# A change to a kernel

A Trainium2 kernel in raw Bass. Each change is traced through the code before it is run; then its result is given, and at the end why.

## The inputs

The reference program's inputs, by name, type and shape:

~~~text
x: float32 [64, 32, 128]
cond_1024: float32 [64, 128]
L0_cond_Wx: float32 [128, 128]
L0_cond_Wh: float32 [128, 128]
L0_cond_b: float32 [128]
L0_ffn_ws1: float32 [128, 128]
L0_ffn_bs1: float32 [128]
L0_ffn_ws2: float32 [128, 128]
L0_ffn_bs2: float32 [128]
L0_ffn_We1: float32 [31, 128, 128]
L0_ffn_Be1: float32 [31, 128]
L0_ffn_We2: float32 [31, 128, 128]
L0_ffn_Be2: float32 [31, 128]
L0_ffn_Wr: float32 [128, 31]
L0_ffn_br: float32 [31]
L1_cond_gate_w: float32 [384, 4]
L1_cond_gate_b: float32 [4]
L1_cond_time_w: float32 [128, 8]
L1_cond_time_b: float32 [8]
L1_cond_ew1: float32 [4, 128, 512]
L1_cond_eb1: float32 [4, 512]
L1_cond_ew2: float32 [4, 512, 128]
L1_cond_eb2: float32 [4, 128]
L1_cond_sw1: float32 [128, 512]
L1_cond_sb1: float32 [512]
L1_cond_sw2: float32 [512, 128]
L1_cond_sb2: float32 [128]
L1_ffn_gate_w: float32 [8, 128]
L1_ffn_w1: float32 [8, 128, 512]
L1_ffn_b1: float32 [8, 512]
L1_ffn_w2: float32 [8, 512, 128]
L1_ffn_b2: float32 [8, 128]
~~~

## The kernel

This version passes the check below. Parts that the changes do not touch are left out, as marked.

~~~python
from contextlib import ExitStack
import concourse.bass as bass
from concourse import mybir
ACT = mybir.ActivationFunctionType
ALU = mybir.AluOpType
AX = mybir.AxisListType.X
F32 = mybir.dt.float32
F32R = mybir.dt.float32r
BF16 = mybir.dt.bfloat16
I32 = mybir.dt.int32
U32 = mybir.dt.uint32
B, T, D = 64, 32, 128
NT = B * T
P = 128
# ... lines 15 to 18 left out
E0, K0 = 31, 3
N0 = E0 + 1
EC, KC = 4, 2
NC_ = EC + 1
EF, KF = 8, 2
FC = 4
H = FC * P
GW = 32
T_HEAD = T_WRIST = T // 3
# ... lines 28 to 30 left out
R_BC = R_B0 + N0
R_BF = R_BC + NC_ * FC
R_YC = R_BF + EF * FC
R_GF = R_YC + NC_
ROWS = R_GF + EF
# ... lines 36 to 39 left out
TR = 256
# ... lines 41 to 43 left out
NT0 = E0 + DYN0
ROWS0 = E0 * STR0 + TR
XR0 = 12
# ... lines 47 to 56 left out
SEEN = {0: (0, NT), 1: (0, NT), 2: None, 3: (T_HEAD * B, NT), 4: (0, NT)}
def y_bank(u):
    return (0, SQ)[u] if u < 2 else (u + 1) % 2
def columns(e, q):
    a, b = q * C0, (q + 1) * C0
    if e == 2:
        lo, hi = T_HEAD * B, (T_HEAD + T_WRIST) * B
        spans = [(a, min(b, lo)), (max(a, hi), b)]
    else:
        lo, hi = SEEN[e]
# ... lines 67 to 70 left out
UNITS = [(0, q, 0, C0) for q in ORDER]
# ... lines 72 to 75 left out
GROUPS = [(4 * q, 4, max(u for u in range(NU) if UNITS[u][1] == q)) for q in range(Q1 - 1)]
# ... lines 77 to 82 left out
def cast_by_vector(u, f):
    return f == FC - 1 and u % 2 == 0
N_CAST = [sum(cast_by_vector(u, f) for u in range(n // FC + 1) for f in range(FC if u < n // FC else n % FC + 1))
          for n in range(ITEMS)]
def adds_upto(u):
# ... lines 88 to 103 stand in the diff
    with ctx:
        TOP = 207 * KB
        base = (nc.sbuf_base + 63) // 64 * 64
        ctx.enter_context(nc.sbuf_tensor("arena", [P, TOP // 4], F32))
        def at(name, offset, shape, dt):
            return nc.alloc_sbuf_tensor_at(name, shape, dt, offset=base + offset)
        free = [190 * KB + 896]
        def sb(name, shape, dt):
            size = 1
            for n in shape[1:]:
                size *= n
            size *= 2 if dt == BF16 else 4
            t = at(name, free[0], shape, dt)
            free[0] += (size + 31) // 32 * 32
            assert free[0] <= TOP, (name, free[0])
            return t
        def sem(name):
# ... lines 121 to 140 stand in the diff
        wc1 = at("wc1", 64 * KB, [P, NC_, 2, H], F32R)
        wc2 = at("wc2", 84 * KB, [P, NC_, 2, H], F32R)
        rawc1 = at("rawc1", 64 * KB, [P, NC_, 2, H], F32)
        rawc2 = at("rawc2", 84 * KB, [P, NC_, 2, H], F32)
        b2diag = at("b2diag", 0, [P, TILES, D], F32)
        xtok = at("xtok", 114 * KB, [P, 2, 4, D], F32)
        hid0 = at("hid0", 109 * KB, [P, 3, C0], F32)
        yg0 = at("yg0", 129 * KB, [P, 3, C0], F32)
# ... lines 149 to 155 stand in the diff
        xr_b = at("xr_b", 24 * KB, [P, XR0 // 2, 2, D], F32)
        yr = at("yr", 167 * KB, [P, 4, 2, D], F32)
        hr = at("hr", 171 * KB, [P, 3, TR], F32)
        xs0 = at("xs0", 175 * KB, [P, 3, TR], F32)
        w1d0 = at("w1d0", 187 * KB, [P, 2, D], F32)
# ... lines 161 to 167 stand in the diff
        empty9 = at("empty9", 104 * KB, [P, S1, ROW], F32)
        nat = at("nat", 182 * KB, [P, TILES, D], F32)
        stage = at("stage", 182 * KB, [P, TILES, ROW], F32)
# ... lines 171 to 188 left out
        cols = sb("cols", [P, ROWS], F32)
# ... lines 190 to 255 left out
        cnt = sb("cnt", [P, EF], F32)
        below = sb("below", [P, P], BF16)
# ... lines 258 to 278 stand in the diff
        xd = nc.dram_tensor("xd", (ROWS0, D), F32, kind="Internal").ap()
        yd = nc.dram_tensor("yd", (NT0 * TR, D), F32, kind="Internal").ap()
        disp = nc.dram_tensor("disp", (RANKS * S1, ROW), F32, kind="Internal").ap()
        out2 = nc.dram_tensor("out2_d", (NT, D), F32, kind="Internal").ap()
        disp_rs = disp.rearrange("(r s) c -> r s c", s=S1)
        disp_k = disp.rearrange("(k p s) c -> k p (s c)", p=P, s=S1)
        out_rows = out.rearrange("b t d -> (b t) d")
# ... lines 286 to 296 left out
        s_g0a = [sem(f"s_g0a{p}") for p in range(2)]
        s_yst = [sem(f"s_yst{k}") for k in range(4)]
# ... lines 299 to 306 stand in the diff
        s_sum = sem("s_sum")
# ... lines 308 to 334 left out
        s_v = sem("s_v")
# ... lines 336 to 367 left out
        s_exc = sem("s_exc")
# ... lines 369 to 375 stand in the diff
        s_gatp = sem("s_gatp")
# ... lines 377 to 385 left out
        s_idx = sem("s_idx")
# ... lines 387 to 402 stand in the diff
        out_v = out.rearrange("b (i s) d -> s b i d", s=2)
        out2_v = out2.rearrange("(b i s) d -> s b i d", b=B, s=2)
# ... lines 405 to 411 left out
        def multi(row, engine, most):
            return nc.values_load_multi_w_load_instructions(
                row, engines=[engine], min_val=0, max_val=most,
                skip_runtime_bounds_check_because="the tables hold every value below its limit")[1]
        def dense_gate(n):
            k = n - J0
            if n < N_A:
                return g0a[:, k // NG0 % 2, k % NG0, :]
# ... lines 420 to 427 stand in the diff
            added(eng, NTAU - 1)
            for k in parts:
                eng.dma_start(o1[:, 4 * k:4 * k + 4, :], out_p[:, 4 * k:4 * k + 4, :]).then_inc(s_yst[k], 16)
# ... lines 431 to 448 stand in the diff
                for s in range(2):
# ... lines 450 to 500 left out
            def load0(t):
                at_row = (t * STR0 if t < E0 else first_of0[t - E0])
                rows_of = xd[at_row:at_row + TR, :] if t < E0 else xd[bass.ds(at_row, TR), :]
# ... lines 504 to 517 left out
            for t in range(NT0):
                store0(t)
                if t + XR0 < NT0:
                    sp.wait_ge(s_tr, t + 1)
# ... lines 522 to 530 left out
                                     (ew2[e - 1] if e else sw2).rearrange("(c p) f -> p c f", p=P)).then_inc(s_wc2, 16)
# ... lines 532 to 548 stand in the diff
                    sp.dma_start(out_v[s, :, 4 * q:4 * q + 4, :],
                                 xtok[64 * s:64 * s + 64, q % 2, :, :]).then_inc(s_base[q % 2], 16)
            for k in range(2):
                sp.wait_ge(s_base[k], 64)
# ... lines 553 to 578 stand in the diff
                for s in range(2):
# ... lines 580 to 597 stand in the diff
            sp.wait_ge(s_fin, 64)
        @block.gpsimd
        def _(pool):
            G = nc.gpsimd
            G.memset(ident[:], 0.0).then_inc(s_zero, 1)
# ... lines 603 to 605 left out
            for table in (lg0, take8, lgc, lgf, take8c, take8f):
                G.memset(table[:], NEG).then_inc(s_const, 1)
            G.memset(gates[:, :, E0:N0], 1.0).then_inc(s_const, 1)
            made = [0]
            def link(ins):
                made[0] += 1
                ins.then_inc(s_pk, 1)
                pool.wait_ge(s_pk, made[0])
            link(G.iota(ci[:], pattern=[[1, 32]], base=0, channel_multiplier=0))
# ... lines 615 to 621 stand in the diff
            link(G.memset(ones_b[:], 1.0))
            link(G.affine_select(out=below[:], in_=ones_b[:], compare_op=ALU.is_gt, fill=0.0, base=0,
# ... lines 624 to 628 left out
            G.memset(empty9[:, :, D:D + 1].bitcast(I32), AWAY).then_inc(s_away, 1)
            pool.wait_ge(s_xp, TILES)
            G.memset(zero0[:], 0.0).then_inc(s_away, 1)
# ... lines 632 to 666 left out
            for i in range(T0):
                for k in range(K0):
                    G.indirect_dma_start(
                        out=ygat[:, i, k, :], out_offset=None, in_=yd,
                        in_offset=bass.IndirectOffsetOnAxis(ap=idxy[:, i, k:k + 1].bitcast(U32), axis=0),
                        bounds_check=NT0 * TR - 1, oob_is_err=False).then_inc(s_gath[i // 4], 16)
# ... lines 673 to 688 left out
            def send(most, ready):
                n = sent
                while n < len(to_send) and n < sent + most and to_send[n][0] < ready:
                    g, i, k = to_send[n]
                    if n == 0:
                        pool.wait_ge(s_fill, 16 * (E0 + 1 + N_PIECE))
# ... lines 695 to 701 left out
            for u in range(NU):
                if u == Q1 + 1:
# ... lines 704 to 724 stand in the diff
        def _(act):
            A = nc.scalar
            act.dma_start(wx[:], Wx).then_inc(s_rnnw, 16)
            act.dma_start(rb_c[:], rb.unsqueeze(1)).then_inc(s_rnnw, 16)
            act.wait_ge(s_cond, 2)
            nc.scalar.activation(silu_e[:], cond2[:], ACT.Exp, scale=-1.0).then_inc(s_silue, 1)
            def route_exp(q, cut, n, shifts):
                act.wait_ge(s_shift, shifts)
                nc.scalar.activation(ex[:, cut, 0:n], g_r1[:, cut, 0:n], ACT.Exp).then_inc(s_ex, 1)
            act.wait_ge(s_rnnw, 64)
            for t in range(T):
                act.wait_ge(s_step, t + 1)
                A.activation(h_f[:, t * B:(t + 1) * B], ps[:, t % 2, 0:B], ACT.Tanh,
                             bias=rb_c[:, 0:1]).then_inc(s_h, 1)
# ... lines 739 to 743 left out
            def item0(n):
# ... lines 745 to 751 left out
                A.activation(hid0[:, n % 3, :], bank(z_bank(n)), ACT.Gelu,
                             bias=cols[:, R_B0 + e:R_B0 + e + 1]).then_inc(s_hid0, 1)
            for n in range(N_A):
                item0(n)
            def wc_high(k):
                w, raw, e = (wc1, rawc1, k) if k < NC_ else (wc2, rawc2, k - NC_)
# ... lines 758 to 762 left out
            for t in range(NT0):
                act.wait_ge(s_m1, t + 1)
                if t < E0:
                    bias = cols[:, R_B0 + 1 + t:R_B0 + 2 + t]
                else:
                    act.wait_ge(s_w1d0, 2 * (t - E0) + 2)
                    bias = b1d0[:, (t - E0) % 2:(t - E0) % 2 + 1]
# ... lines 770 to 783 left out
            def tokens_out(g):
                i, n, _ = GROUPS[g]
# ... lines 786 to 788 left out
            for u in range(NU):
                e, q, lo, hi = UNITS[u]
                for f in range(FC):
                    n = FC * u + f
                    src = bank(4 + n % 4)[:, lo:hi]
                    bias = cols[:, R_BC + e * FC + f:R_BC + e * FC + f + 1]
# ... lines 795 to 800 left out
                    if not cast_by_vector(u, f):
                        if n >= RING:
                            act.wait_ge(s_y, n - RING + 1)
                        A.activation(hid_hi[:, n % RING, lo:hi], src, ACT.Gelu_apprx_tanh,
                                     bias=bias).then_inc(s_hia, 1)
# ... lines 806 to 811 left out
                    if n in (22, 25, 28, 31):
# ... lines 813 to 816 left out
                        A.activation(xtok[:, k % 2, :, :], bank(3).rearrange("p (i d) -> p i d", d=D),
                                     ACT.Copy).then_inc(s_xte, 1)
                    if n == 16:
                        act.wait_ge(s_lac, 1)
                        A.activation(la[:], ps[:, 2, 0:EC], ACT.Copy).then_inc(s_la, 1)
                    if n == 18:
                        act.wait_ge(s_shc, 1)
                        A.activation(ex_c[:], sh_c[:], ACT.Exp).then_inc(s_exc, 1)
                    if n == 22:
                        act.wait_ge(s_gcp, 1)
                        A.activation(gc_T[:].rearrange("p e b -> p (e b)"), ps[:, 2, 64:64 + EC * B],
                                     ACT.Copy).then_inc(s_gcT, 1)
# ... lines 829 to 833 left out
            A.activation(gat[:], stage[:, :, D + 1:ROW], ACT.Exp).then_inc(s_gexp, 1)
            for k in range(4):
# ... lines 836 to 885 stand in the diff
            chain = [0]
            def link(ins):
                chain[0] += 1
                ins.then_inc(s_v, 1)
                dve.wait_ge(s_v, chain[0])
# ... lines 891 to 901 left out
            V.tensor_tensor(silu2[:], cond2[:], silu_e[:], ALU.mult).then_inc(s_silu, 1)
# ... lines 903 to 1196 left out
            def evac(u):
                e, q, a, b = UNITS[u]
                bias = cols[:, R_YC + e:R_YC + e + 1]
                dve.wait_ge(s_y, FC * u + FC)
                if e == 0:
                    V.tensor_scalar(c_f[:, q * C0:(q + 1) * C0], bank(y_bank(u)), bias, None, ALU.add).then_inc(s_ev, 1)
# ... lines 1203 to 1205 left out
                V.scalar_tensor_tensor(yg[:, u % 2, a:b].rearrange("p (t b) -> p t b", b=B),
                                       bank(y_bank(u))[:, a:b].rearrange("p (t b) -> p t b", b=B), bias,
                                       gc_T[:, e - 1, :].unsqueeze(1).broadcast_to([P, (b - a) // B, B]),
                                       ALU.add, ALU.mult).then_inc(s_ev, 1)
            def own_add(u):
                _, q, a, b = UNITS[u]
                dve.wait_ge(s_ev, u + 1)
                add = V.tensor_tensor(c_f[:, q * C0 + a:q * C0 + b], c_f[:, q * C0 + a:q * C0 + b],
                                      yg[:, u % 2, a:b], ALU.add)
                if u in ENDS:
# ... lines 1216 to 1233 stand in the diff
                link(V.tensor_copy(lgf[:, 0:nt, 0:EF],
                                   ps[:, 2, 320:320 + nt * EF].rearrange("p (i e) -> p i e", e=EF)))
                for i in range(nt):
                    V.max(top8f[:, i, :], lgf[:, i, 0:EF]).then_inc(s_v, 1)
                    chain[0] += 1
                dve.wait_ge(s_v, chain[0])
                link(V.tensor_copy(take8f[:, 0:nt, 0:KF], top8f[:, 0:nt, 0:KF]))
                for i in range(nt):
                    V.match_replace(left_f[:, i, :], take8f[:, i, :], lgf[:, i, :], TAKEN).then_inc(s_v, 1)
                    chain[0] += 1
                dve.wait_ge(s_v, chain[0])
                V.tensor_tensor(taken_f[:, i0:i0 + nt, :], left_f[:, 0:nt, 0:EF], lgf[:, 0:nt, 0:EF],
                                ALU.not_equal).then_inc(s_tk, 1)
                V.tensor_tensor(stage[:, i0:i0 + nt, D + 1:ROW], lgf[:, 0:nt, 0:EF],
                                top8f[:, 0:nt, 0:1].broadcast_to([P, nt, EF]), ALU.subtract).then_inc(s_row, 1)
            def route1_places(g):
                i0, nt, _ = GROUPS[g]
# ... lines 1251 to 1256 left out
                V.tensor_reduce(pick[:, 0:nt, 0], slotv[:, 0:nt, :], AX, ALU.max).then_inc(s_v, 1)
                V.tensor_reduce(pick[:, 0:nt, 1], slotv[:, 0:nt, :], AX, ALU.add).then_inc(s_v, 1)
                chain[0] += 2
                dve.wait_ge(s_v, chain[0])
                link(V.tensor_tensor(pick[:, 0:nt, 1], pick[:, 0:nt, 1], pick[:, 0:nt, 0], ALU.subtract))
                V.tensor_scalar(idx[:, i0:i0 + nt, :], pick[:, 0:nt, :], -1.0, None, ALU.add).then_inc(s_idx, 1)
                link(V.tensor_tensor(cnt[:], cnt[:], ranks[:, nt, :], ALU.add))
                V.scalar_tensor_tensor(run9[:], ranks[:, nt, :], float(S1), run9[:],
# ... lines 1265 to 1273 stand in the diff
                link(V.tensor_tensor(t_past[:], cf[0:1, 0:DYN].unsqueeze(2).broadcast_to([1, DYN, EF]),
                                     t_end[:].unsqueeze(1).broadcast_to([1, DYN, EF]), ALU.is_ge))
                link(V.tensor_reduce(t_e[:], t_past[:], AX, ALU.add))
# ... lines 1277 to 1283 stand in the diff
                dve.wait_ge(s_gexp, 1)
                link(V.tensor_reduce(gsum[:], gat[:], AX, ALU.add))
                link(V.reciprocal(grec[:], gsum[:]))
                link(V.tensor_tensor(gat[:], gat[:], taken_f[:], ALU.mult))
                V.tensor_tensor(gat[:], gat[:], grec[:].unsqueeze(2).broadcast_to([P, TILES, EF]),
# ... lines 1289 to 1296 stand in the diff
                    n = FC * u + f
                    if cast_by_vector(u, f):
# ... lines 1299 to 1301 left out
                    lo(n, a, b)
                    if f == FC - 1 and u:
# ... lines 1304 to 1311 stand in the diff
                        x1(2)
                        x1_lo(2)
# ... lines 1314 to 1333 left out
            route1_top(NG - 1)
# ... lines 1335 to 1395 stand in the diff
        def _(pe):
            M = nc.tensor
            def mm3(o, wts, src, start=True, stop=True):
                (wa, wb), (va, vb) = wts, src
                M.matmul(o, wa, va, start=start, stop=False, skip_group_check=True)
                M.matmul(o, wa, vb, start=False, stop=False, skip_group_check=True)
                return M.matmul(o, wb, va, start=False, stop=stop, skip_group_check=True)
            def x_tile(i):
# ... lines 1404 to 1407 left out
                M.transpose(ps[:, 4 + i % 2, 0:P], nat[:, i, :], ident[:]).then_inc(s_xp, 1)
# ... lines 1409 to 1412 left out
            M.transpose(ps[:, 6, 0:B], cond_n[:], ident[0:B, 0:B]).then_inc(s_condp, 1)
# ... lines 1414 to 1445 left out
            def ranks0(q):
# ... lines 1447 to 1451 left out
                M.matmul(to[:, 0:4, :], below[:], taken[:, 4 * q:4 * q + 4, 0:E0], start=True, stop=False,
                         skip_group_check=True)
# ... lines 1454 to 1614 left out
            def tokens(g):
                i0, nt, _ = GROUPS[g]
# ... lines 1617 to 1630 left out
            def ranks(g):
                i0, nt, _ = GROUPS[g]
# ... lines 1633 to 1693 left out
            M.transpose(ps[:, 2, 128:256], gat[:].rearrange("p i e -> p (i e)"), ident[:]).then_inc(s_gatp, 1)
            pe.wait_ge(s_b2, 16 * TILES)
            pe.wait_ge(s_gatT, 1)
            for k in range(4):
# ... lines 1698 to 1743 stand in the diff
            _, expert_of = nc.values_load_multi_w_load_instructions(
                tab[0:1, 1, 0:DYN], engines=[mybir.EngineType.PE], min_val=0, max_val=EF - 1,
# ... lines 1746 to 1755 stand in the diff
_INS = ['x', 'cond_1024', 'L0_cond_Wx', 'L0_cond_Wh', 'L0_cond_b', 'L0_ffn_ws1', 'L0_ffn_bs1', 'L0_ffn_ws2',
# ... lines 1757 to 1775 left out
~~~

## The check

Each version is built for the chip and then run in the instruction-level simulator with its race detector on. The run must end, and the outputs must be finite and agree with the reference within bounds. A version can fail by a data race, a semaphore race, a deadlock, NaN or inf, wrong values, a read of memory that it has not written, or a refusal by the build. The simulator fills memory that was never written with NaN and refuses most reads of bytes that still belong to an earlier tile.

## Change 1, to the kernel above

~~~diff
--- before.py
+++ after.py
@@ -88,16 +88,18 @@
     return sum(1 for a in ADDS if a <= u)
 S1 = EF + 1
 ROW = D + 1 + EF
-TS = 256
+TS = 128
 STATIC = EF
 DYN = NT * KF // TS - 1
 NTAU = STATIC + DYN
+NPAIR = (NTAU + 1) // 2
 RANKS = NT
+M1 = RANKS // TS - 1
 N_PIECE = RANKS // P
 AWAY = 1 << 20
 XR = 16
 KB = 1024
-WR = 4
+W1 = 4
 def build(nc, x, cond, Wx, Wh, rb, ws1, bs1, ws2, bs2, We1, Be1, We2, Be2, Wr, br,
           cgw, cgb, ctw, ctb, ew1, eb1, ew2, eb2, sw1, sb1, sw2, sb2, fgw, fw1, fb1, fw2, fb2, out):
     ctx = ExitStack()
@@ -121,20 +123,17 @@
             return ctx.enter_context(nc.semaphore(name))
         x_f = at("x_f", 0, [P, NT], F32)
         xrow_a = at("xrow_a", 96 * KB, [P, XR, 2, ROW], F32)
-        xrow_b = at("xrow_b", 8 * KB, [P, NTAU - XR, 2, ROW], F32)
+        xrow_b = at("xrow_b", 8 * KB, [P, NPAIR - XR, 2, ROW], F32)
         h_f = at("h_f", 8 * KB, [P, NT], F32)
         c_f = at("c_f", 8 * KB, [P, NT], F32)
-        w1d = at("w1d", 74 * KB, [P, 2, 2, H], F32R)
+        w1d = at("w1d", 74 * KB, [P, W1, H], F32)
         in_hi = at("in_hi", 16 * KB, [P, NT], F32R)
         in_lo = at("in_lo", 24 * KB, [P, NT], F32R)
-        hid2h = at("hid2h", 16 * KB, [P, FC, TS], F32R)
-        hid2l = at("hid2l", 20 * KB, [P, FC, TS], F32R)
-        xs_hl = at("xs_hl", 24 * KB, [P, 3, 2, TS], F32R)
+        xs1 = at("xs1", 24 * KB, [P, 3, 2 * TS], F32)
+        hid1 = at("hid1", 118 * KB, [P, 3, FC, 2 * TS], F32)
         raw1 = at("raw1", 135 * KB, [P, N0, D], F32)
         raw2 = at("raw2", 151 * KB, [P, N0, D], F32)
-        wf2 = at("wf2", 32 * KB, [P, EF, FC, 2, P], F32R)
-        rawf_a = at("rawf_a", 64 * KB, [P, 2, H], F32)
-        rawf_b = at("rawf_b", 84 * KB, [P, 2, H], F32)
+        wf2 = at("wf2", 32 * KB, [P, EF, FC, P], F32)
         yg = at("yg", 109 * KB, [P, 2, C0], F32)
         g0a = at("g0a", 64 * KB, [P, 2, NG0, C0], F32)
         g0c = at("g0c", 32 * KB, [P, 2, 2, C0], F32)
@@ -149,7 +148,7 @@
         hid = at("hid", 118 * KB, [P, 4, C0], F32)
         hid_hi = at("hid_hi", 126 * KB, [P, RING, C0], F32R)
         hid_lo = at("hid_lo", 138 * KB, [P, RING, C0], F32R)
-        wf1 = at("wf1", 150 * KB, [P, EF, 2, H], F32R)
+        wf1 = at("wf1", 150 * KB, [P, EF, H], F32)
         gates_T = at("gates_T", 167 * KB, [GW, NT], F32)
         stage0 = at("stage0", 84 * KB, [P, T0, D], F32)
         xr_a = at("xr_a", 16 * KB, [P, XR0 // 2, 2, D], F32)
@@ -161,7 +160,6 @@
         zero0 = at("zero0", 189 * KB, [P, 2, D], F32)
         ygat = at("ygat", 168 * KB, [P, T0, K0, D], F32)
         ysb = at("ysb", 82 * KB, [P, 3, 2, D], F32)
-        bsb = at("bsb", 85 * KB, [P, 2, 2, D], F32)
         o2 = at("o2", 88 * KB, [P, TILES, D], F32)
         obias = at("obias", 88 * KB, [P, TILES, D], F32)
         o1 = at("o1", 16 * KB, [P, TILES, D], F32)
@@ -258,21 +256,22 @@
         ones_b = sb("ones_b", [P, P], BF16)
         ci = sb("ci", [P, 32], I32)
         cf = sb("cf", [P, 32], F32)
-        kk = sb("kk", [P, EF - 1], F32)
+        kk = sb("kk", [P, M1], F32)
         upto = sb("upto", [P, EF, EF], F32)
+        t_more = at("t_more", 48 * KB, [1, EF, M1], F32)
         t_cmp = sb("t_cmp", [1, EF, EF], F32)
         t_m = sb("t_m", [1, EF], F32)
         t_end = sb("t_end", [1, EF], F32)
-        t_past = sb("t_past", [1, DYN, EF], F32)
-        t_pm = sb("t_pm", [1, DYN, EF], F32)
+        t_past = at("t_past", 49 * KB, [1, DYN, EF], F32)
+        t_pm = at("t_pm", 50 * KB, [1, DYN, EF], F32)
         t_e = sb("t_e", [1, DYN], F32)
         t_off = sb("t_off", [1, DYN], F32)
-        tab = sb("tab", [1, 2, 16], I32)
+        tab = sb("tab", [1, 2, 32], I32)
         exf = sb("exf", [P, 4, 2, EF], F32)
         ssum_f = sb("ssum_f", [P, 2], F32)
         rsum_f = sb("rsum_f", [P, 2], F32)
         g_f = sb("g_f", [P, 4, 2], F32)
-        b1d = sb("b1d", [P, 2, FC], F32)
+        b1d = sb("b1d", [P, W1, FC], F32)
         ps = ctx.enter_context(nc.psum_tensor("ps", [P, 8, 512], F32))
         bank = lambda n: ps[:, n, :]
         gt_d = nc.dram_tensor("gt_d", (GW, C0), F32, kind="Internal").ap()
@@ -299,8 +298,10 @@
         s_fill = sem("s_fill")
         s_base = [sem(f"s_base{p}") for p in range(2)]
         s_disp = sem("s_disp")
-        s_ld = [sem(f"s_ld{k}") for k in range(NTAU)]
-        s_w1d = [sem(f"s_w1d{k}") for k in range(2)]
+        s_ld = [sem(f"s_ld{k}") for k in range(NPAIR)]
+        s_w1d = [sem(f"s_w1d{k}") for k in range(W1)]
+        s_wf1 = sem("s_wf1")
+        s_wf2 = sem("s_wf2")
         s_sa = [sem(f"s_sa{k}") for k in range(2)]
         s_gath = s_sa + [s_disp]
         s_o2 = sem("s_o2")
@@ -369,7 +370,6 @@
         s_gc = sem("s_gc")
         s_gcp = sem("s_gcp")
         s_gcT = sem("s_gcT")
-        s_wfl = sem("s_wfl")
         s_b2z = sem("s_b2z")
         s_gexp = sem("s_gexp")
         s_gat = sem("s_gat")
@@ -387,16 +387,13 @@
         s_run = sem("s_run")
         s_tab = sem("s_tab")
         s_tr = sem("s_tr")
-        s_xhi = sem("s_xhi")
         s_xlo = sem("s_xlo")
         s_m1 = sem("s_m1")
         s_ra = sem("s_ra")
         s_rb = sem("s_rb")
-        s_hl = sem("s_hl")
         s_exf = sem("s_exf")
         s_g = sem("s_g")
         s_m2 = sem("s_m2")
-        s_bs = sem("s_bs")
         s_yev = sem("s_yev")
         block = ctx.enter_context(nc.Block())
         x_v = x.rearrange("b (i s) d -> s b i d", s=2)
@@ -420,8 +417,14 @@
             return g0c[:, (k - NA) // 2 % 2, (k - NA) % 2, :]
         def by_act(n):
             return n + 1 - N_CAST[n]
-        def added(eng, t):
-            eng.wait_ge(s_sa[t % 2], 16 * 4 * K0 + 32 * (t // 2 + 1))
+        def added(eng, h):
+            eng.wait_ge(s_sa[h % 2], 16 * 4 * K0 + 16 * (h // 2 + 1))
+        def two(t):
+            return [(a, 2 * t + a) for a in range(2) if 2 * t + a < NTAU]
+        def rows_in(t):
+            return 16 if 2 * t < STATIC else 16 * len(two(t))
+        def loaded(t):
+            return rows_in(t) + (16 * (NT0 // XR0) if t < XR0 else 0)
         def xrow(t):
             return xrow_a[:, t, :, :] if t < XR else xrow_b[:, t - XR, :, :]
         def merge(eng, parts):
@@ -431,18 +434,12 @@
             for k in parts:
                 eng.wait_ge(s_sum, k + 1)
                 eng.dma_start(out_p[:, 4 * k:4 * k + 4, :], o1[:, 4 * k:4 * k + 4, :]).then_inc(s_fin, 16)
-        def hid_at(t, f):
-            return hid[:, 2 * (t % 2) + f // 2, TS * (f % 2):TS * (f % 2) + TS]
-        def hid_pair(t, h):
-            return hid[:, 2 * (t % 2) + h, :]
-        def split_at(t, f, hi):
-            if t % 3 == 2:
-                return (hid2h if hi else hid2l)[:, f, :]
-            return (hid_hi if hi else hid_lo)[:, 2 * (t % 3) + f // 2, TS * (f % 2):TS * (f % 2) + TS]
-        def split_pair(t, h, hi):
-            if t % 3 == 2:
-                return (hid2h if hi else hid2l)[:, 2 * h:2 * h + 2, :].rearrange("p a b -> p (a b)")
-            return (hid_hi if hi else hid_lo)[:, 2 * (t % 3) + h, :]
+        def hid_at(t, f, a):
+            return hid1[:, t % 3, f, TS * a:TS * a + TS]
+        def first_at(t, f, a):
+            return bank(2 + 2 * (t % 2) + f // 2)[:, 2 * TS * (f % 2) + TS * a:2 * TS * (f % 2) + TS * a + TS]
+        def out_at(a):
+            return bank(6 + a)[:, 0:P]
         @block.sync
         def _(sp):
             def quarter(q):
@@ -532,17 +529,10 @@
             for k in range(2, (E0 - NA + 1) // 2):
                 sp.wait_ge(s_hg0, NA + 2 * k - 2)
                 gates_c(k)
-            def wf_load(k):
-                e, layer = k // 2, k % 2
-                dst = (rawf_a, rawf_b)[k % WR // 2][:, k % 2, :]
-                if layer == 0:
-                    sp.dma_start(dst, fw1[e]).then_inc(s_yst[k % WR], 16)
-                else:
-                    sp.dma_start(dst.rearrange("p (c f) -> p c f", f=P),
-                                 fw2[e].rearrange("(c p) f -> p c f", p=P)).then_inc(s_yst[k % WR], 16)
             sp.wait_ge(s_y, 4 * FC)
-            for k in range(WR):
-                wf_load(k)
+            sp.dma_start(wf1[:], fw1.rearrange("e k f -> k e f")).then_inc(s_wf1, 16)
+            for e in range(EF):
+                sp.dma_start(wf2[:, e, :, :], fw2[e].rearrange("(c p) f -> p c f", p=P)).then_inc(s_wf2, 16)
             for q in range(Q1):
                 sp.wait_ge(s_xte, q + 1)
                 for s in range(2):
@@ -553,26 +543,26 @@
             sp.wait_ge(s_b2z, 1)
             for i in range(TILES):
                 sp.dma_start(b2diag[i * EF:(i + 1) * EF, i, :], fb2).then_inc(s_b2, 16)
-            for k in range(WR, 2 * EF):
-                sp.wait_ge(s_wfl, k - WR + 1)
-                wf_load(k)
             def load(t):
-                rows_of = disp_rs[0:TS, t, :] if t < STATIC else disp[bass.ds(first_of[t - STATIC], TS, step=S1), :]
-                sp.dma_start(xrow(t), rows_of.rearrange("(a p) c -> p a c", p=P)).then_inc(s_ld[t], 16)
-            def weights(t):
-                j = t - STATIC
+                if 2 * t < STATIC:
+                    sp.dma_start(xrow(t), disp_rs[0:TS, 2 * t:2 * t + 2, :]).then_inc(s_ld[t], 16)
+                    return
+                for a, h in two(t):
+                    sp.dma_start(xrow(t)[:, a, :], disp[bass.ds(first_of[h - STATIC], TS, step=S1), :]
+                                 ).then_inc(s_ld[t], 16)
+            def weights(j):
                 e = expert_of[j]
-                if j >= 2:
-                    sp.wait_ge(s_m1, NT0 + 2 * (t - 2) + 2)
-                    sp.wait_ge(s_rb, t - 1)
+                t = (STATIC + j) // 2
+                if j >= W1:
+                    sp.wait_ge(s_m1, NT0 + 2 * (t - W1 // 2) + 2)
+                    sp.wait_ge(s_rb, t - W1 // 2 + 1)
                 else:
-                    sp.wait_ge(s_wfl, 2 * EF)
-                sp.dma_start(w1d[:, j % 2, :, :].bitcast(F32),
-                             wf1[:, bass.ds(e, 1), :, :].rearrange("p o a b -> p (o a) b").bitcast(F32)
-                             ).then_inc(s_w1d[j % 2], 16)
-                sp.dma_start(b1d[:, j % 2, :], cols[:, bass.ds(e * FC + R_BF, FC)]).then_inc(s_w1d[j % 2], 16)
+                    sp.wait_ge(s_wf1, 16)
+                sp.dma_start(w1d[:, j % W1, :], wf1[:, bass.ds(e, 1), :].rearrange("p o f -> p (o f)")
+                             ).then_inc(s_w1d[j % W1], 16)
+                sp.dma_start(b1d[:, j % W1, :], cols[:, bass.ds(e * FC + R_BF, FC)]).then_inc(s_w1d[j % W1], 16)
             sp.wait_ge(s_disp, 16 * (T0 * K0 + 4 * K0 + TILES * KF))
-            for t in range(STATIC):
+            for t in range(STATIC // 2):
                 load(t)
             for k in range(4):
                 sp.wait_ge(s_ob, k + 1)
@@ -580,18 +570,15 @@
                     sp.dma_start(out2_v[s, :, 4 * k:4 * k + 4, :],
                                  obias[64 * s:64 * s + 64, 4 * k:4 * k + 4, :]).then_inc(s_base2, 16)
             sp.wait_ge(s_tab, 5)
-            _, first_of = nc.values_load_multi_w_load_instructions(
-                tab[0:1, 0, 0:DYN], engines=[mybir.EngineType.SP], min_val=0, max_val=(RANKS - TS) * S1 + EF,
-                skip_runtime_bounds_check_because="tables() holds every value below its limit")
-            _, expert_of = nc.values_load_multi_w_load_instructions(
-                tab[0:1, 1, 0:DYN], engines=[mybir.EngineType.SP], min_val=0, max_val=EF - 1,
-                skip_runtime_bounds_check_because="tables() holds every value below its limit")
-            weights(STATIC)
-            weights(STATIC + 1)
-            for t in range(STATIC, NTAU):
+            expert_of = multi(tab[0:1, 1, 0:W1], mybir.EngineType.SP, EF - 1)
+            for j in range(W1):
+                weights(j)
+            first_of = multi(tab[0:1, 0, 0:DYN], mybir.EngineType.SP, (RANKS - TS) * S1 + EF)
+            for t in range(STATIC // 2, NPAIR):
                 load(t)
-            for t in range(STATIC + 2, NTAU):
-                weights(t)
+            expert_of += multi(tab[0:1, 1, W1:DYN], mybir.EngineType.SP, EF - 1)
+            for j in range(W1, DYN):
+                weights(j)
             added(sp, NTAU - 2)
             sp.dma_start(o2[:], out2.rearrange("(p r) d -> p r d", r=TILES)).then_inc(s_o2, 16)
             merge(sp, (0, 2))
@@ -615,7 +602,7 @@
             link(G.tensor_copy(cf[:], ci[:]))
             link(G.tensor_copy(run9[:], cf[:, 1:EF + 1]))
             link(G.memset(cnt[:], 0.0))
-            link(G.tensor_scalar(kk[:], cf[:, 1:EF], float(TS), None, ALU.mult))
+            link(G.tensor_scalar(kk[:], cf[:, 1:M1 + 1], float(TS), None, ALU.mult))
             link(G.memset(upto[:], 1.0))
             link(G.affine_select(out=upto[:], in_=upto[:], compare_op=ALU.is_ge, fill=0.0, base=0,
                                  pattern=[[1, EF], [-1, EF]], channel_multiplier=0))
@@ -704,21 +691,20 @@
                     biases()
                 sent = send(2 if u < NU - 4 else 3, sum(1 for g in range(NG) if ENDS[g] + 4 <= u))
             sent = send(len(to_send), NG)
-            for t in range(NTAU):
-                pool.wait_ge(s_yev, 2 * t + 2)
-                if t == 0:
+            for h in range(NTAU):
+                pool.wait_ge(s_yev, h + 1)
+                if h == 0:
                     for k in range(2):
                         pool.wait_ge(s_base[k], 64)
-                if t == 1:
+                if h == 1:
                     pool.wait_ge(s_base2, 16 * 8)
-                if t >= 2:
-                    added(pool, t - 2)
-                for a in range(2):
-                    G.indirect_dma_start(
-                        out=(out_rows, out2)[t % 2],
-                        out_offset=bass.IndirectOffsetOnAxis(ap=xrow(t)[:, a, D:D + 1].bitcast(U32), axis=0),
-                        in_=ysb[:, t % 3, a, :], in_offset=None, bounds_check=NT - 1, oob_is_err=False,
-                        compute_op=ALU.add).then_inc(s_sa[t % 2], 16)
+                if h >= 2:
+                    added(pool, h - 2)
+                G.indirect_dma_start(
+                    out=(out_rows, out2)[h % 2],
+                    out_offset=bass.IndirectOffsetOnAxis(ap=xrow(h // 2)[:, h % 2, D:D + 1].bitcast(U32), axis=0),
+                    in_=ysb[:, h // 2 % 3, h % 2, :], in_offset=None, bounds_check=NT - 1, oob_is_err=False,
+                    compute_op=ALU.add).then_inc(s_sa[h % 2], 16)
             added(pool, NTAU - 1)
             added(pool, NTAU - 2)
         @block.scalar
@@ -836,50 +822,33 @@
                 act.wait_ge(s_obp, k + 1)
                 A.activation(obias[:, 4 * k:4 * k + 4, :].rearrange("p i d -> p (i d)"), bank(4 + k),
                              ACT.Copy).then_inc(s_ob, 1)
-            def split_x(t):
-                act.wait_ge(s_tr, NT0 + t + 1)
-                if t >= 3:
-                    act.wait_ge(s_m1, NT0 + 2 * (t - 3) + 2)
-                A.activation(xs_hl[:, t % 3, 0, :], bank(t % 2)[:, 0:TS], ACT.Copy).then_inc(s_xhi, 1)
             def exps(t):
+                act.wait_ge(s_ld[t], loaded(t))
                 if t >= 4:
-                    act.wait_ge(s_g, t - 3)
-                A.activation(exf[:, t % 4, :, :], xrow(t)[:, :, D + 1:ROW], ACT.Exp).then_inc(s_exf, 1)
+                    act.wait_ge(s_g, 2 * (t - 3))
+                n = len(two(t))
+                A.activation(exf[:, t % 4, 0:n, :], xrow(t)[:, 0:n, D + 1:ROW], ACT.Exp).then_inc(s_exf, 1)
             for t in range(2):
-                split_x(t)
                 exps(t)
-            for t in range(NTAU + 2):
-                if t >= 2:
-                    k = t - 2
-                    act.wait_ge(s_g, k + 1)
-                    for a in range(2):
-                        act.wait_ge(s_m2, 2 * k + a + 1)
-                        if k >= 2:
-                            act.wait_ge(s_yev, 2 * (k - 2) + a + 1)
-                        A.activation(bsb[:, k % 2, a, :], bank(6 + a)[:, P:2 * P], ACT.Copy,
-                                     scale=g_f[:, k % 4, a:a + 1]).then_inc(s_bs, 1)
-                if t < NTAU:
-                    if t >= 2:
-                        act.wait_ge(s_hl, t - 1)
-                    for h in range(2):
-                        act.wait_ge(s_m1, NT0 + 2 * t + h + 1)
-                        if t >= STATIC and h == 0:
-                            act.wait_ge(s_w1d[(t - STATIC) % 2], 32 * ((t - STATIC) // 2 + 1))
-                        for to_hi in range(1 + h):
-                            if to_hi and t >= 3:
-                                act.wait_ge(s_m2, 2 * (t - 3) + 2)
-                            for f in (2 * h, 2 * h + 1):
-                                if t < STATIC:
-                                    bias = cols[:, R_BF + t * FC + f:R_BF + t * FC + f + 1]
-                                else:
-                                    bias = b1d[:, (t - STATIC) % 2, f:f + 1]
-                                op = A.activation(split_at(t, f, True) if to_hi else hid_at(t, f),
-                                                  bank(2 + 2 * (t % 2) + h)[:, TS * (f % 2):TS * (f % 2) + TS],
-                                                  ACT.Relu, bias=bias)
-                        op.then_inc((s_ra, s_rb)[h], 1)
-                        if h == 0 and t + 2 < NTAU:
-                            split_x(t + 2)
-                            exps(t + 2)
+            for t in range(NPAIR):
+                for f in range(FC):
+                    if f % 2 == 0:
+                        act.wait_ge(s_m1, NT0 + 2 * t + f // 2 + 1)
+                    if t >= 3 and f == 0:
+                        act.wait_ge(s_m2, 2 * (t - 3) + 2)
+                    for a, h in two(t):
+                        if h < STATIC:
+                            bias = cols[:, R_BF + h * FC + f:R_BF + h * FC + f + 1]
+                        else:
+                            j = h - STATIC
+                            if f == 0:
+                                act.wait_ge(s_w1d[j % W1], 32 * (j // W1 + 1))
+                            bias = b1d[:, j % W1, f:f + 1]
+                        op = A.activation(hid_at(t, f, a), first_at(t, f, a), ACT.Relu, bias=bias)
+                    if f % 2:
+                        op.then_inc((s_ra, s_rb)[f // 2], 1)
+                    if f == 1 and t + 2 < NPAIR:
+                        exps(t + 2)
             merge(act, (1, 3))
         @block.vector
         def _(dve):
@@ -1216,18 +1185,6 @@
                     add.then_inc(s_c, 1)
                 else:
                     link(add)
-            def wf_split(k):
-                e, layer = k // 2, k % 2
-                raw = (rawf_a, rawf_b)[k % WR // 2][:, k % 2, :]
-                hi, low = wf1[:, e, 0, :], wf1[:, e, 1, :]
-                if layer == 1:
-                    raw = raw.rearrange("p (c f) -> p c f", f=P)
-                    hi, low = wf2[:, e, :, 0, :], wf2[:, e, :, 1, :]
-                dve.wait_ge(s_yst[k % WR], 16 * (NT0 // 4 + k // WR + 1))
-                if k == 2 * (EF - 2):
-                    dve.wait_ge(s_fill, 16 * (E0 + 1 + N_PIECE))
-                link(V.tensor_copy(hi, raw))
-                V.tensor_tensor(low, raw, hi.bitcast(F32), ALU.subtract).then_inc(s_wfl, 1)
             def route1_top(g):
                 i0, nt, _ = GROUPS[g]
                 dve.wait_ge(s_lgf, g + 1)
@@ -1265,9 +1222,9 @@
                                        ALU.mult, ALU.add).then_inc(s_run, 1)
                 dve.wait_ge(s_run, SQ + g + 1)
             def tables():
-                link(V.tensor_tensor(t_cmp[:, :, 0:EF - 1], cnt[0:1, :].unsqueeze(2).broadcast_to([1, EF, EF - 1]),
-                                     kk[0:1, :].unsqueeze(1).broadcast_to([1, EF, EF - 1]), ALU.is_gt))
-                link(V.tensor_reduce(t_m[:], t_cmp[:, :, 0:EF - 1], AX, ALU.add))
+                link(V.tensor_tensor(t_more[:], cnt[0:1, :].unsqueeze(2).broadcast_to([1, EF, M1]),
+                                     kk[0:1, :].unsqueeze(1).broadcast_to([1, EF, M1]), ALU.is_gt))
+                link(V.tensor_reduce(t_m[:], t_more[:], AX, ALU.add))
                 link(V.tensor_tensor(t_cmp[:], upto[0:1, :, :], t_m[:].unsqueeze(1).broadcast_to([1, EF, EF]),
                                      ALU.mult))
                 link(V.tensor_reduce(t_end[:], t_cmp[:], AX, ALU.add))
@@ -1277,7 +1234,7 @@
                 link(V.tensor_tensor(t_pm[:], t_past[:], t_m[:].unsqueeze(1).broadcast_to([1, DYN, EF]), ALU.mult))
                 link(V.tensor_reduce(t_off[:], t_pm[:], AX, ALU.add))
                 link(V.tensor_tensor(t_off[:], cf[0:1, 1:DYN + 1], t_off[:], ALU.subtract))
-                link(V.tensor_scalar(t_off[:], t_off[:], float(RANKS // TS - 1), float(TS * S1), ALU.min, ALU.mult))
+                link(V.tensor_scalar(t_off[:], t_off[:], float(M1), float(TS * S1), ALU.min, ALU.mult))
                 V.tensor_tensor(tab[:, 0, 0:DYN], t_off[:], t_e[:], ALU.add).then_inc(s_tab, 1)
                 V.tensor_scalar(tab[:, 1, 0:DYN], t_e[:], float(EF - 1), None, ALU.min).then_inc(s_tab, 1)
             def gates_of_tokens():
@@ -1289,8 +1246,6 @@
                                 ALU.mult).then_inc(s_gat, 1)
                 dve.wait_ge(s_gatp, 1)
                 V.tensor_copy(gatT[:], ps[:, 2, 128:256]).then_inc(s_gatT, 1)
-            EARLY = 10
-            FIRST_WF = 6
             for u in range(NU):
                 e, q, a, b = UNITS[u]
                 for f in range(FC):
@@ -1304,8 +1259,6 @@
                         evac(u - 1)
                         if u - 1 >= Q1:
                             own_add(u - 1)
-                    if f == 1 and FIRST_WF <= u < FIRST_WF + EARLY:
-                        wf_split(u - FIRST_WF)
                     if n in (3, 4):
                         combine(1, n - 3)
                     if n == 5:
@@ -1335,61 +1288,45 @@
             route1_places(NG - 1)
             gates_of_tokens()
             tables()
-            for k in range(EARLY, 2 * EF):
-                wf_split(k)
             dve.wait_ge(s_tab, 5)
             _, expert_of = nc.values_load_multi_w_load_instructions(
                 tab[0:1, 1, 0:DYN], engines=[mybir.EngineType.DVE], min_val=0, max_val=EF - 1,
                 skip_runtime_bounds_check_because="tables() holds every value below its limit")
-            def split_x(t):
-                dve.wait_ge(s_xhi, t + 1)
-                V.tensor_tensor(xs_hl[:, t % 3, 1, :], bank(t % 2)[:, 0:TS], xs_hl[:, t % 3, 0, :].bitcast(F32),
-                                ALU.subtract).then_inc(s_xlo, 1)
+            def x_rows(t):
+                n = len(two(t)) * TS
+                dve.wait_ge(s_tr, NT0 + t + 1)
+                if t >= 3:
+                    dve.wait_ge(s_m1, NT0 + 2 * (t - 3) + 2)
+                V.tensor_copy(xs1[:, t % 3, 0:n], bank(t % 2)[:, 0:n]).then_inc(s_xlo, 1)
             def gate_f(t):
+                n = len(two(t))
                 dve.wait_ge(s_exf, t + 1)
-                if t >= STATIC:
-                    j = t - STATIC
-                    e = bass.ds(expert_of[j], 1)
-                else:
-                    e = slice(t, t + 1)
-                link(V.tensor_reduce(ssum_f[:], exf[:, t % 4, :, :], AX, ALU.add))
-                link(V.reciprocal(rsum_f[:], ssum_f[:]))
+                link(V.tensor_reduce(ssum_f[:, 0:n], exf[:, t % 4, 0:n, :], AX, ALU.add))
+                link(V.reciprocal(rsum_f[:, 0:n], ssum_f[:, 0:n]))
                 if t >= 4:
                     dve.wait_ge(s_yev, 2 * (t - 4) + 2)
-                V.tensor_tensor(g_f[:, t % 4, :].unsqueeze(2), exf[:, t % 4, :, e], rsum_f[:].unsqueeze(2),
-                                ALU.mult).then_inc(s_g, 1)
+                for a, h in two(t):
+                    e = slice(h, h + 1) if h < STATIC else bass.ds(expert_of[h - STATIC], 1)
+                    V.tensor_tensor(g_f[:, t % 4, a:a + 1], exf[:, t % 4, a, e], rsum_f[:, a:a + 1],
+                                    ALU.mult).then_inc(s_g, 1)
+                dve.wait_ge(s_g, 2 * t + n)
             for t in range(2):
-                split_x(t)
-            for t in range(NTAU + 2):
+                x_rows(t)
+            for t in range(NPAIR + 2):
                 if t >= 2:
-                    k = t - 2
-                    for a in range(2):
-                        dve.wait_ge(s_bs, 2 * k + a + 1)
-                        if k >= 3 and a == 0:
-                            added(dve, k - 3)
-                        V.scalar_tensor_tensor(ysb[:, k % 3, a, :], bank(6 + a)[:, 0:P], g_f[:, k % 4, a:a + 1],
-                                               bsb[:, k % 2, a, :], ALU.mult, ALU.add).then_inc(s_yev, 1)
-                if t < NTAU:
-                    for h in range(2):
-                        if h == 0:
-                            dve.wait_ge(s_ra, t + 1)
-                            if t >= 3:
-                                dve.wait_ge(s_m2, 2 * (t - 3) + 2)
-                            V.tensor_copy(split_pair(t, 0, True), hid_pair(t, 0)).then_inc(s_v, 1)
-                            chain[0] += 1
-                            dve.wait_ge(s_v, chain[0])
-                        else:
-                            dve.wait_ge(s_rb, t + 1)
-                        op = V.tensor_tensor(split_pair(t, h, False), hid_pair(t, h),
-                                             split_pair(t, h, True).bitcast(F32), ALU.subtract)
-                        if h == 0:
-                            if t + 2 < NTAU:
-                                split_x(t + 2)
-                            gate_f(t)
-                    op.then_inc(s_hl, 1)
+                    for a, h in two(t - 2):
+                        dve.wait_ge(s_m2, h + 1)
+                        if h >= 6:
+                            added(dve, h - 6)
+                        V.tensor_scalar(ysb[:, (t - 2) % 3, a, :], out_at(a), g_f[:, (t - 2) % 4, a:a + 1],
+                                        None, ALU.mult).then_inc(s_yev, 1)
+                if t + 2 < NPAIR:
+                    x_rows(t + 2)
+                if t < NPAIR:
+                    gate_f(t)
             dve.wait_ge(s_o2, 16)
             for k in range(4):
-                dve.wait_ge(s_yst[k], 16 * (NT0 // 4 + 2 * EF // WR + 1))
+                dve.wait_ge(s_yst[k], 16 * (NT0 // 4 + 1))
                 V.tensor_tensor(o1[:, 4 * k:4 * k + 4, :], o1[:, 4 * k:4 * k + 4, :], o2[:, 4 * k:4 * k + 4, :],
                                 ALU.add).then_inc(s_sum, 1)
         @block.tensor
@@ -1698,46 +1635,40 @@
                 M.matmul(bank(4 + k), gatT[:], b2diag[:, 4 * k:4 * k + 4, :].rearrange("p i d -> p (i d)"),
                          start=True, stop=True).then_inc(s_obp, 1)
             def turn(t):
-                pe.wait_ge(s_ld[t], 16 + (16 * (NT0 // XR0) if t < XR0 else 0))
+                pe.wait_ge(s_ld[t], loaded(t))
                 if t >= 2:
                     pe.wait_ge(s_xlo, NT0 + t - 1)
-                for a in range(2):
+                for a, _ in two(t):
                     op = M.transpose(bank(t % 2)[:, a * P:(a + 1) * P], xrow(t)[:, a, 0:D], ident[:])
                 op.then_inc(s_tr, 1)
             def first(t):
                 pe.wait_ge(s_xlo, NT0 + t + 1)
-                if t < STATIC:
-                    pe.wait_ge(s_wfl, 2 * t + 1)
-                else:
-                    pe.wait_ge(s_w1d[(t - STATIC) % 2], 32 * ((t - STATIC) // 2 + 1))
-                for h in range(2):
-                    if t >= 2:
-                        pe.wait_ge((s_ra, s_rb)[h], t - 1)
-                    for f in (2 * h, 2 * h + 1):
-                        wts = wf1[:, t, :, :] if t < STATIC else w1d[:, (t - STATIC) % 2, :, :]
-                        op = mm3(bank(2 + 2 * (t % 2) + h)[:, TS * (f % 2):TS * (f % 2) + TS],
-                                 (wts[:, 0, f * P:(f + 1) * P], wts[:, 1, f * P:(f + 1) * P]),
-                                 (xs_hl[:, t % 3, 0, :], xs_hl[:, t % 3, 1, :]))
-                    op.then_inc(s_m1, 1)
+                pe.wait_ge(s_wf1, 16)
+                for _, h in two(t):
+                    if h >= STATIC:
+                        j = h - STATIC
+                        pe.wait_ge(s_w1d[j % W1], 32 * (j // W1 + 1))
+                for f in range(FC):
+                    if t >= 2 and f % 2 == 0:
+                        pe.wait_ge((s_ra, s_rb)[f // 2], t - 1)
+                    for a, h in two(t):
+                        wts = wf1[:, h, :] if h < STATIC else w1d[:, (h - STATIC) % W1, :]
+                        op = M.matmul(first_at(t, f, a), wts[:, f * P:(f + 1) * P],
+                                      xs1[:, t % 3, a * TS:(a + 1) * TS], start=True, stop=True, skip_group_check=True)
+                    if f % 2:
+                        op.then_inc(s_m1, 1)
             def out_of(t):
-                if t >= STATIC:
-                    j = t - STATIC
-                    e = bass.ds(expert_of[j], 1)
-                else:
-                    e = slice(t, t + 1)
-                pe.wait_ge(s_wfl, 2 * min(t, STATIC - 1) + 2)
-                pe.wait_ge(s_hl, t + 1)
-                for a in range(2):
+                pe.wait_ge(s_wf2, 16 * EF)
+                for a, h in two(t):
+                    e = slice(h, h + 1) if h < STATIC else bass.ds(expert_of[h - STATIC], 1)
                     if t >= 1:
                         pe.wait_ge(s_yev, 2 * (t - 1) + a + 1)
-                    o = bank(6 + a)
                     for f in range(FC):
-                        s = slice(a * P, (a + 1) * P)
-                        w = wf2[:, e, f, :, :].rearrange("p o a b -> p (o a b)")
-                        M.matmul(o[:, 0:2 * P], split_at(t, f, True)[:, s], w, start=f == 0, stop=False,
-                                 skip_group_check=True)
-                        op = M.matmul(o[:, 0:P], split_at(t, f, False)[:, s], w[:, 0:P], start=False,
-                                      stop=f == FC - 1, skip_group_check=True)
+                        if a == 0 and f % 2 == 0:
+                            pe.wait_ge((s_ra, s_rb)[f // 2], t + 1)
+                        op = M.matmul(out_at(a), hid_at(t, f, a),
+                                      wf2[:, e, f, :].rearrange("p o d -> p (o d)"), start=f == 0, stop=f == FC - 1,
+                                      skip_group_check=True)
                     op.then_inc(s_m2, 1)
             pe.wait_ge(s_ob, 4)
             pe.wait_ge(s_tab, 5)
@@ -1746,10 +1677,10 @@
                 skip_runtime_bounds_check_because="tables() holds every value below its limit")
             for t in range(2):
                 turn(t)
-            for t in range(NTAU + 1):
-                if t < NTAU:
+            for t in range(NPAIR + 1):
+                if t < NPAIR:
                     first(t)
-                if t + 2 < NTAU:
+                if t + 2 < NPAIR:
                     turn(t + 2)
                 if t >= 1:
                     out_of(t - 1)
~~~

### Trace

1. The diff in order.
- Constants: `TS` 256→128, so `DYN` = 2048·2/128 − 1 = 31, `NTAU` = 39, `NPAIR` = 20, `M1` = 15; `W1 = 4` replaces `WR`.
- Arena: `xrow_b` smaller; `w1d`, `wf1`, `wf2` single F32; `xs1` and `hid1` replace the split pairs; `rawf_*` and `bsb` go.
- Small tables: `kk`, `tab`, `b1d` grow; `t_more`, `t_past`, `t_pm` go to 48–51 KB.
- Semaphores: `s_ld` 20, `s_w1d` 4, new `s_wf1`, `s_wf2`; `s_wfl`, `s_xhi`, `s_hl`, `s_bs` go.
- Helpers `added`, `two`, `rows_in`, `loaded`, `hid_at`, `first_at`, `out_at`.
- SP: direct `wf1`/`wf2` loads, `load`, `weights`, register loads.
- Pool: one scatter per half. ACT: `exps` and Relu per half.
- DVE: `wf_split` removed, `tables`, `x_rows`, `gate_f`, evacuation. PE: `turn`, `first`, `out_of`; banks 0–7.

2. Sizes. `w1d` is 4·512·4 = 8 KB at 74–82. `wf2` is 8·4·128·4 = 16 KB at 32–48; `wf1` is 16 KB at 150–166. `hid1` is 12 KB at 118–130; `xs1` is 3 KB at 24–27. `t_more` is 480 bytes at 48 KB; `t_past` and `t_pm` are 992 bytes each in 1 KB gaps, starting where `wf2` ends. In the `sb` area, two 480-byte tables leave; `kk` gains 32, `tab` 128, `b1d` 32, `t_e` and `t_off` 64 each. The total shrinks.

3. Does the early weight DMA overwrite live data? SP waits `s_y >= 4 * FC`, 16, then writes 150–166 and 32–48. The printed aliases are `raw2` (151–167), `raw1`'s last KB, and `g0c` (32–40). `UNITS` begins with expert 0 over all quarters, so s_y = 16 needs layer 0's result for every quarter; its earlier matmuls on PE have completed. The skill page on TensorE says matmuls complete in program order. DVE's reads of `g0c` come before its `lo` casts that feed those units. `hid_lo` with six slots ends at 150. Left-out buffers in 40–48 cannot be judged; the printed aliases close.

4. Which waits went with `wf_split`? SP used to wait on `s_wfl` before `load`. Static loads now write 96–100.3 KB, over `wc2`. They still follow `s_disp >= 16 * (T0 * K0 + 4 * K0 + TILES * KF)`, which counts every dispatch; the last group's dispatch needs `idx` derived from the last C unit, so `wc2` has been read. PE replaces its weight waits by `s_wf1 >= 16` and `s_wf2 >= 16 * EF` = 128, exactly one and eight DMAs. `s_yst` loses four DMAs each, and the final wait goes from NT0//4 + 4 + 1 to NT0//4 + 1 units: consistent.

5. Tables. `cf[:, 1:M1 + 1]` is columns 1–15 and `cf[0:1, 1:DYN + 1]` is 1–31 of 32. Extra tiles number ceil(c/128) − 1 per expert, each strictly below c/128 for a nonzero count; the total is below 32, so 31 suffice. An expert with 2048 rows needs 15, equal to `M1`. The last address is 1920·9 + 8 + 127·9 = 18431, inside 18432 rows. `t_more` is written before `tensor_reduce` reads it, with `link` between; the others likewise.

6. Row loads. `xrow(t)` for t = 0 takes experts 0 and 1 of `disp_rs[0:128, 0:2, :]`, shape [128, 2, 137], one increment of 16. At t = 4, halves 8 and 9 load separately: `loaded(4)` asks for 32 plus layer 0's part, which `t < XR0` keeps. At t = 19, `two(19)` holds only half 38; transposes, `exps`, the copy width n = 128 and the gate all use that list, so nothing unwritten is read. Slots are never reused: sixteen plus four.

7. Weight slots. Half j = 4 is in pair t = 6; SP waits `s_m1 >= NT0 + 2 * 4 + 2` and `s_rb >= 5`, the completion of pair 4 where j = 0 was used. Both readers, PE and ACT, are covered. Each use adds 32 and PE waits 32·(j//4 + 1). Could another use's increment satisfy the wait early? No, SP issues the next only after those two waits. For j = 30 the pair is 19; the previous holder j = 26 was in pair 17, as waited.

8. PSUM and matmul. `first_at(t, f, a)` occupies 128 columns at 256·(f%2) + 128·a, four pieces filling a 2 KB bank. Each is a single start-and-stop matmul, so the zero-region clearing of the PSUM page loses no partial sum. Banks 2–5 are rewritten at t after `s_ra`/`s_rb` reach t − 1, the end of pair t − 2. ACT reads a bank only after its `s_m1`. In `out_of`, half a owns bank 6 + a, and waits `s_yev >= 2 * (t - 1) + a + 1`. `turn(t)` waits `NT0 + t - 1`, after `x_rows(t-2)`. At the start, PE waits `s_ob >= 4` for banks 4–7.

9. Ring reuse. `xs1` at t = 3 waits for `first(0)`. `hid1` at t = 3 waits `s_m2 >= 2`, both halves of pair 0. `ysb` at half 6 waits `added(dve, 0)`. `exf` at t = 4 waits `s_g >= 2`, gate 0. `g_f` waits `s_yev`. `hid1`'s first write over `hid_hi` follows `s_m1`, hence after PE's C matmuls. `added(h)` counts 16 per half by parity, and the pool waits for h − 2 before sharing the semaphore.

10. Is there a cycle? PE runs `first(t)`, `turn(t+2)`, `out_of(t-1)`. DVE at t evacuates t − 2, copies t + 2, then gates t. At t = 2, evacuation needs `out_of(0)`, issued at PE's t = 1; that needs ACT's pair 0. `x_rows(4)` needs `turn(4)` in PE's t = 2, which precedes `out_of(1)`. `out_of(1)` needs `s_yev` of pair 0, already passed by DVE. ACT's `exps(t+2)` needs gate t − 2, also earlier. At t = 19, `s_m2` reaches 39, `s_yev` 39.

11. End. Half 38 goes to `out`, 37 to `out2`; `added(sp, 37)` guards `out2` and `merge` waits 38. Parity matches.

12. Registers: SP loads 4, then 31, then 27 values, the last group after `first_of` has been used; whether the builder's register limit matters is undecided by the printed lines.

13. The riskiest new access is the early DMA into `wf1` and `wf2`; `sp.wait_ge(s_y, 4 * FC)` closes its printed aliases. No definite fault remains, so a pass is forecast, with doubt about unseen buffers and register count.

Verdict before the run: it passes the check (chance of passing: 80 in 100).

### Result

The version passed the check. It also gave the right result on a Trainium2 chip.

## Why change 1 passed

A near version failed with a data race:

~~~text
PsumBankConflict: PSUM bank conflict (core 0): PE WRITE(ps) and the earlier DVE READ(ps) both use PSUM bank 6, partitions 0-31, and nothing orders them: the earlier instruction is DVE instruction #632 and engine PE is only synchronized with DVE instructions through #622.
[cut]
~~~

From that version to this one:

~~~diff
--- before.py
+++ after.py
@@ -439,6 +439,6 @@
         def first_at(t, f, a):
             return bank(2 + 2 * (t % 2) + f // 2)[:, 2 * TS * (f % 2) + TS * a:2 * TS * (f % 2) + TS * a + TS]
-        def out_at(t, a):
-            return bank(6 + a)[:, P * (t % 2):P * (t % 2) + P]
+        def out_at(a):
+            return bank(6 + a)[:, 0:P]
         @block.sync
         def _(sp):
@@ -1319,5 +1319,5 @@
                         if h >= 6:
                             added(dve, h - 6)
-                        V.tensor_scalar(ysb[:, (t - 2) % 3, a, :], out_at(t - 2, a), g_f[:, (t - 2) % 4, a:a + 1],
+                        V.tensor_scalar(ysb[:, (t - 2) % 3, a, :], out_at(a), g_f[:, (t - 2) % 4, a:a + 1],
                                         None, ALU.mult).then_inc(s_yev, 1)
                 if t + 2 < NPAIR:
@@ -1662,10 +1662,10 @@
                 for a, h in two(t):
                     e = slice(h, h + 1) if h < STATIC else bass.ds(expert_of[h - STATIC], 1)
-                    if t >= 2:
-                        pe.wait_ge(s_yev, 2 * (t - 2) + a + 1)
+                    if t >= 1:
+                        pe.wait_ge(s_yev, 2 * (t - 1) + a + 1)
                     for f in range(FC):
                         if a == 0 and f % 2 == 0:
                             pe.wait_ge((s_ra, s_rb)[f // 2], t + 1)
-                        op = M.matmul(out_at(t, a), hid_at(t, f, a),
+                        op = M.matmul(out_at(a), hid_at(t, f, a),
                                       wf2[:, e, f, :].rearrange("p o d -> p (o d)"), start=f == 0, stop=f == FC - 1,
                                       skip_group_check=True)
~~~

The change breaks most easily where PE starts a new second-layer result while VectorE still reads the previous one from the same PSUM bank. `out_at(a)` is `bank(6 + a)[:, 0:P]`, so half a of every pair uses bank 6 + a again. The line that holds it is `pe.wait_ge(s_yev, 2 * (t - 1) + a + 1)`. VectorE increments `s_yev` once per half in order, so the count h + 1 with h = 2(t − 1) + a means that pair t − 1's half a has been evacuated.

The near version gave alternate pairs separate columns, `P * (t % 2)`, and waited only for `2 * (t - 2) + a + 1`, with no wait on `s_yev` at t = 1. Disjoint columns still lie in one bank. Its message names a PE write and an earlier DVE read of bank 6, partitions 0-31, with PE synchronized only through #622 and the read at #632. That is likely an `out_of` matmul of half a = 0 against the `V.tensor_scalar` of the pair before; the message does not name the lines.

The PSUM page of the Trainium skill states the rule: guard by bank and quadrant, not by address. It reports such collisions as errors with wrong data, so the near version would likely end in an error or wrong values on a chip; it was not run there.

The trace in hindsight. The forecast was right. Step 8 decided it: half a owns bank 6 + a and waits `s_yev >= 2 * (t - 1) + a + 1`, which is the near version's missing wait. Step 13 ranked the early weight DMA as riskiest instead.

Step 10's "already passed by DVE" holds only in VectorE's program order, where pair 0's evacuation precedes `x_rows(4)`; read as time it is false, since nothing makes VectorE finish pair 0 before PE reaches `out_of(1)`. Of VectorE's loop work, `turn(4)` needs only `x_rows(2)`. The wait is free of a cycle because evacuating pair 0 needs `out_of(0)` and, in VectorE's program order, `x_rows(2)`, `gate_f(0)`, `x_rows(3)` and `gate_f(1)`, and none of these needs `out_of(1)` or later work on PE.

The `g0c` read order in step 3 rested on left-out lines. The result settles for this build the register count of step 12 and the unseen aliases in 40–48 KB.

To carry over. When an accumulator's double buffer is laid out as column halves of one PSUM bank, check that the writer's wait covers the previous reader of that bank, not merely of those columns.
